# A change to a kernel

A Trainium2 kernel in raw Bass. Each change is traced through the code before it is run; then its result is given, and at the end why.

## The inputs

From the reference program:

~~~python
kernel_name = 'mk_gnn_preln_d1_gnn_r8_b86b4c'
_drawn_inputs = setup_inputs
def setup_inputs(seed: int=0):
    np.random.seed(seed)
    _w = jnp.asarray
    def _rec_inputs():
        import jax
        import jax.numpy as jnp
        _gk = jax.random.key(seed)
        x = -0.000202 + 1 * jax.random.normal(jax.random.fold_in(_gk, 1), (12500, 64), jnp.float32)
        src = jax.random.randint(jax.random.fold_in(_gk, 2), (400000,), 0, 12500, jnp.int32)
        dst = jax.random.randint(jax.random.fold_in(_gk, 3), (400000,), 0, 12500, jnp.int32)
        _o = jnp.argsort(dst, stable=True)
        src = src[_o]
        dst = dst[_o]
        return (x, src, dst)
    x, src, dst = _rec_inputs()
    def _L0_gnn_setup():
        import jax, jax.numpy as jnp
        import numpy as np
        N = 12500
        E = 150000
        D = 64
        L = 3
        key = jax.random.key(seed)
        ks = jax.random.split(key, 8)
        s = 1.0 / np.float32(np.sqrt(D))
        x = jax.random.normal(ks[0], (N, D), jnp.float32)
        edge_index = jax.random.randint(ks[1], (2, E), 0, N, dtype=jnp.int32)
        W1 = jax.random.normal(ks[2], (L, D, D), jnp.float32) * s
        b1 = jnp.zeros((L, D), jnp.float32)
        W2 = jax.random.normal(ks[3], (L, D, D), jnp.float32) * s
        b2 = jnp.zeros((L, D), jnp.float32)
        Wf = jax.random.normal(ks[4], (D, D), jnp.float32) * s
        bf = jnp.zeros((D,), jnp.float32)
        return {'x': x, 'edge_index': edge_index, 'W1': W1, 'b1': b1, 'W2': W2, 'b2': b2, 'Wf': Wf, 'bf': bf}
    _L0_gnn_all = _L0_gnn_setup()
    _L0_gnn_in = {k: v for k, v in _L0_gnn_all.items() if k in ('W1', 'b1', 'W2', 'b2', 'Wf', 'bf')}
    del _L0_gnn_all
    return {'x': x, 'src': src, 'dst': dst, 'L0_gnn_W1': _L0_gnn_in['W1'], 'L0_gnn_b1': _L0_gnn_in['b1'], 'L0_gnn_W2': _L0_gnn_in['W2'], 'L0_gnn_b2': _L0_gnn_in['b2'], 'L0_gnn_Wf': _L0_gnn_in['Wf'], 'L0_gnn_bf': _L0_gnn_in['bf']}
def setup_inputs(seed=0):
    import zlib
    import numpy as np
    out = dict(_drawn_inputs(seed))
    spreads = {'L0_gnn_b1': (0.0, 0.1), 'L0_gnn_b2': (0.0, 0.1), 'L0_gnn_bf': (0.0, 2.0)}
    factors = {'x': 119.276}
    for name, (base, spread) in spreads.items():
        noise = np.random.default_rng([zlib.crc32(name.encode()), seed]).standard_normal(out[name].shape)
        drawn = base * np.exp(spread * noise) if base else spread * noise
        out[name] = jnp.asarray(drawn.astype(out[name].dtype))
    for name, factor in factors.items():
        out[name] = (out[name] * factor).astype(out[name].dtype)
    return out
~~~

## The kernel

This version passes the check below. Parts that the changes do not touch are left out, as marked.

~~~python
from contextlib import ExitStack
import numpy as np
import concourse.bass as bass
# ... lines 4 to 10 stand in the diff
P = 128
N, D, L, E = 12500, 64, 3, 400000
KT = -(-N // P)
# ... lines 14 to 21 stand in the diff
GRAN = 16
ROWS = E // GRAN
FAN = 32
TOP = -(-ROWS // FAN)
LAST_START = ROWS - WIN // GRAN
# ... lines 27 to 34 stand in the diff
ROUND = 12582912.0
BIG = 1 << 24
BATCH = 2
BKEYS = BATCH * TRIO
# ... lines 39 to 53 stand in the diff
LN_SUM_TO_MEAN = 1.0 / D
def gnn_kernel(nc, x, src, dst, W1, b1, W2, b2, Wf, bf, out):
    ctx = ExitStack()
    with ctx:
        def sb(name, shape, dt):
            return ctx.enter_context(nc.sbuf_tensor(name, shape, dt))
# ... lines 60 to 66 left out
        h0_dram = scratch("h0_dram", (NP, D), F32)
        h_dram = scratch("h_dram", (NP, D), F32)
# ... lines 69 to 75 stand in the diff
        W1s = sb("W1s", [P, L, D], F32)
        W2s = sb("W2s", [D, L, D], F32)
        Wfs = sb("Wfs", [D, D], F32)
        b1s = sb("b1s", [D, L], F32)
        b2s = sb("b2s", [D, L], F32)
        b2row = sb("b2row", [P, L, D], F32)
        bfrow = sb("bfrow", [P, D], F32)
# ... lines 83 to 88 stand in the diff
        node_hi = sb("node_hi", [P, WT], F32)
        cnt = sb("cnt", [P, WT], F32)
        row = sb("row", [P, WT], F32)
        row_i = sb("row_i", [P, WT], I32)
        start_i = sb("start_i", [P, WT], I32)
# ... lines 94 to 107 stand in the diff
            if len(shape) == 2:
                v = v.rearrange("p (a b) -> p a b", a=shape[0])
            if len(shape) == 3:
                v = v.rearrange("p (a b c) -> p a b c", a=shape[0], b=shape[1])
            return v, at + n
        dst_t, at = view(0, [PC], I32, PK)
        src_t, at = view(at, [PC], I32, PK)
        pa, at = view(at, [PC], F32, PK)
        pb, at = view(at, [PC], F32, PK)
        pc, at = view(at, [PC], I32, PK)
        firsts, at = view(at, [ROWS // PK], I32, PK)
        first_i, at = view(at, [TOP], I32, 1)
        first_f, at = view(at, [TOP], F32, 1)
        keys, at = view(0, [4 * WT, KEYS], F16)
        win, end = view(at, [WT, WIN], I32)
        win_row, end = view(end, [WT, WIN], I32)
        win_rowf = win_row.bitcast(F32)
# ... lines 125 to 140 stand in the diff
        V, at = view(at, [SBC], F32, D)
        x_t, at = view(at, [SBT, D], F32)
        out_t, at = view(at, [SBT, D], F32)
        tile_h, at = view(0, [D], F32)
        tile_agg, at = view(at, [D], F32)
        tile_x, at = view(at, [D], F32)
        tile_z, at = view(at, [D], F32)
        tile_hn, at = view(at, [D], F32)
        tile_m, at = view(at, [D], F32)
        zT_g, at = view(at, [P], F32, D)
        uT_g, at = view(at, [P], F32, D)
        hT_g, at = view(at, [P], F32, D)
        vT_g, at = view(at, [P], F32, D)
        e_dst, at = view(at, [1], I32)
        e_src, at = view(at, [1], I32)
        e_to, at = view(at, [1], I32)
        e_srcf, at = view(at, [1], F32)
        e_seen, at = view(at, [1], F32)
        e_msg, at = view(at, [D], F32)
        e_agg, at = view(at, [D], F32)
        e_diag, at = view(at, [P], F32)
# ... lines 162 to 182 stand in the diff
        es = [{n: sem(f"edges_{n}_{l}") for n in (
            "dst_loaded", "src_loaded", "messages", "sums", "vector", "tensor", "added")} for l in range(L)]
        counts_loaded = [sem(f"counts_loaded_{r}") for r in range(RING)]
        counts_stored = [s["counts_stored_0"], s["counts_stored_1"]]
        chain = [0]
        def link(ins, eng):
            chain[0] += 1
            ins.then_inc(s["vector_chain"], 1)
            eng.wait_ge(s["vector_chain"], chain[0])
        passed = {e: sem(f"waits_passed_{e}") for e in ("sync", "scalar", "tensor", "gpsimd")}
        def wait_alone(eng, semaphore, value):
            eng.wait_ge(semaphore, value)
            if not isinstance(value, int):
                eng.sem_inc(passed[{"SP": "sync", "Activation": "scalar", "PE": "tensor", "Pool": "gpsimd"}[eng.engine.name]], 1)
# ... lines 197 to 199 left out
        EDGE_CHUNKS = E // P
        def tiles_before(kind, l, t):
# ... lines 202 to 208 stand in the diff
                    if tile is not None:
                        with eng.Fori(0, KT - 1) as i:
# ... lines 211 to 216 left out
        def _(sp):
# ... lines 218 to 238 left out
            sp.wait_ge(s["h0_made"], 1)
# ... lines 240 to 268 stand in the diff
                    if l == L - 1:
                        load_x(i)
# ... lines 271 to 288 stand in the diff
                n = TAIL if isinstance(i, int) else P
                sp.dma_start(tile_h, (h0_dram if l <= 0 else h_dram)[rows, :]).then_inc(gs["loaded"], 16)
                if l >= 0:
                    sp.dma_start(tile_agg, agg_dram[rows, :]).then_inc(gs["loaded"], 16)
# ... lines 293 to 315 left out
        def _(pool):
            nc.gpsimd.memset(msg[:, KT - 1, :], 0.0).then_inc(s["x_padded"], 1)
            pool.wait_ge(s["x_padded"], 1)
            pool.dma_start(msg[:, 0:KT - 1, :], x[0:(KT - 1) * P, :].rearrange("(k p) d -> p k d", p=P)).then_inc(
# ... lines 320 to 336 stand in the diff
            pool.wait_ge(s["firsts_stored"], 32)
            for t in range(WT):
# ... lines 339 to 347 left out
            pool.wait_ge(s["h0_kept"], -(-KT // 4))
            pool.wait_ge(s["keys_kept"], WT)
# ... lines 350 to 356 stand in the diff
                            [P, KEYS, 2])).then_inc(s["keys_copied"], 1)
                if not first:
                    pool.wait_ge(s["hidden0_done"], i)
                nc.gpsimd.tensor_copy(hS[:], hT[0:D, ds(i * 2 * P, 2 * P)]).then_inc(s["h_copied"], 1)
# ... lines 361 to 363 left out
            for l in range(L):
                pool.wait_ge(s["peak_made"], l + 1)
                nc.gpsimd.partition_all_reduce(scal[:, l, 1:2], scal[:, l, 0:1], P, bass.bass_isa.ReduceOp.max).then_inc(
                    s["peak_shared"], 1)
                if l == L - 1:
# ... lines 369 to 375 stand in the diff
            def edges(l):
# ... lines 377 to 391 left out
        def _(dve):
            v = nc.vector
            dve.wait_ge(s["dst_loaded"], 16)
            v.tensor_copy(firsts, dst_t.rearrange("p (c g) -> p c g", g=GRAN)[:, :, 0]).then_inc(s["firsts_made"], 1)
            dve.wait_ge(s["src_loaded"], 16)
# ... lines 397 to 408 stand in the diff
            v.tensor_copy(first_f, first_i).then_inc(s["tops_cast"], 1)
# ... lines 410 to 443 left out
            v.tensor_scalar(start_i[:], row[:], float(LAST_START), None, ALU.min).then_inc(s["starts_found"], 1)
            dve.wait_ge(s["windows_gathered"], 16 * WT)
            link(v.tensor_scalar(win_row, win, LO_BITS, None, ALU.arith_shift_right), dve)
            link(v.tensor_scalar(win, win, (1 << LO_BITS) - 1, None, ALU.bitwise_and), dve)
# ... lines 448 to 462 stand in the diff
                    last = v.tensor_copy(trio[OVER:P, :, :, 2], over[OVER:P, :, :, 1])
                last.then_inc(s["keys_kept"], 1)
            dve.wait_ge(s["keys_kept"], WT)
            def hot_tile(i, first):
                def compare_keys(out, width, key):
                    v_shape = [P, BKEYS, width // 2, 2]
                    return v.tensor_tensor(
# ... lines 470 to 490 stand in the diff
            dve.wait_ge(s["h0_stored"], 16)
# ... lines 492 to 502 stand in the diff
                v.tensor_reduce(c[0], peak[:, 0:peaks], AX.X, ALU.max).then_inc(s["peak_made"], 1)
                dve.wait_ge(s["peak_shared"], l + 1)
# ... lines 505 to 508 left out
                v.tensor_scalar(c[5], c[4], 2.0 ** 14, None, ALU.mult).then_inc(s["scale_made"], 1)
                for n in range(SPLIT):
                    t = slice(n * SBT, (n + 1) * SBT)
# ... lines 512 to 561 stand in the diff
            v.tensor_tensor(good_i[:], good[0:1, 2:3], good[0:1, 3:4], ALU.mult).then_inc(s["verdict"], 1)
            def tile(l, i):
                if l == -1 and isinstance(i, int):
                    v.memset(msg[:], 0.0).then_inc(gs["zeros_made"], 1)
# ... lines 566 to 603 left out
        def _(act):
# ... lines 605 to 607 left out
            for n in range(-(-KT // 4)):
                w = min(4, KT - 4 * n) * P
                act.wait_ge(s["h0_turned"], n + 1)
                last = a.copy(hT[0:D, n * 4 * P:n * 4 * P + w], ps[0:D, 2 + n % 2, 0:w])
# ... lines 612 to 626 stand in the diff
                        a.activation(uS[:], ps[0:D, 6, 0:2 * P], ACT.Relu, bias=b1s[:, 0:1]).then_inc(
                            s["hidden0_kept"], 1)
            keep_tile(0, True)
            with act.Fori(1, BUILD) as i:
                keep_tile(i, False)
            def epilogue(l, i):
                g = i + l * SB
                for b in range(SBB):
                    act.wait_ge(s["u_done"], g * SBB + b + 1)
                    a.activation(U[:, b * NB:(b + 1) * NB], ps[0:D, 4 + b % 2, 0:NB], ACT.Relu,
                                 bias=b1s[:, l:l + 1]).then_inc(s["u_kept"], 1)
# ... lines 638 to 646 stand in the diff
                    act.wait_ge(s["v_done"], g * SBB + b + 1)
                    a.activation(V[:, b * NB:(b + 1) * NB], ps[0:D, 4 + b % 2, 0:NB], ACT.Relu,
                                 bias=b1s[:, l + 1:l + 2]).then_inc(s["v_kept"], 1)
# ... lines 650 to 660 left out
            def tile(l, i):
# ... lines 662 to 670 left out
                if l < L - 1:
                    act.wait_ge(gs["tensor"], pe_before + (2 if l == -1 else 5))
                    a.activation(vT_g, ps[0:D, 4, 0:P], relu, bias=b1s[:, l + 1:l + 2]).then_inc(gs["scalar"], 1)
            general(act, tile, None)
# ... lines 675 to 681 stand in the diff
                last = t.matmul(ps[:, j, 0:half], ones[0:1, :], first_f[:, j * half:(j + 1) * half], start=True, stop=True)
            last.then_inc(s["tops_spread"], 1)
            pe.wait_ge(s["h0_made"], 1)
            for n in range(-(-KT // 4)):
# ... lines 686 to 689 left out
                last.then_inc(s["h0_turned"], 1)
            pe.wait_ge(s["keys_made"], 1)
            for n in range(WT):
# ... lines 693 to 699 stand in the diff
            pe.wait_ge(s["weights_loaded"], 16 * 8)
# ... lines 701 to 729 stand in the diff
                        for k in range(2):
                            last = t.matmul(ps[:, 7, k * D:(k + 1) * D], uS[:, k * P:(k + 1) * P], W2s[:, 0, :],
                                            start=True, stop=True)
                        last.then_inc(s["message0_done"], 1)
            multiply_tile(0, True)
            with pe.Fori(1, BUILD) as i:
                multiply_tile(i, False)
            def mlp_stage(l, i, n):
# ... lines 738 to 761 left out
                else:
# ... lines 763 to 769 left out
                    for k in range(7):
                        c = (7 * w + k) * P
                        last = t.matmul(ps[:, 6 + w, k * D:(k + 1) * D], frm[:, c:c + P], weights, start=True, stop=True)
                    last.then_inc(s["m_done"], 1)
# ... lines 774 to 789 stand in the diff
                    if c < CH - 1:
                        last.then_inc(s["counts_used"], 1)
# ... lines 792 to 843 left out
~~~

## The check

Each version is built for the chip and then run in the instruction-level simulator with its race detector on. The run must end, and the outputs must be finite and agree with the reference within bounds. A version can fail by a data race, a semaphore race, a deadlock, NaN or inf, wrong values, a read of memory that it has not written, or a refusal by the build. The simulator fills memory that was never written with NaN and refuses most reads of bytes that still belong to an earlier tile.

## Change 1, to the kernel above

~~~diff
--- before.py
+++ after.py
@@ -4,7 +4,7 @@
 from concourse import mybir
 from concourse.alu_op_type import AluOpType as ALU
 F32, F16, F8 = mybir.dt.float32, mybir.dt.float16, mybir.dt.float8e4
-I32, U8 = mybir.dt.int32, mybir.dt.uint8
+I32, U16, U8 = mybir.dt.int32, mybir.dt.uint16, mybir.dt.uint8
 ACT = mybir.ActivationFunctionType
 AX = mybir.AxisListType
 ds = bass.ds
@@ -14,8 +14,10 @@
 NP = KT * P
 TAIL = N - (KT - 1) * P
 GN = 4
+HALF = NP // 2
+HALF_T = KT // 2
 HI = P // GN
-LO = NP // HI
+LO = HALF // HI
 TG = P // GN
 MAIN, OVER = 128, 64
 WIN = MAIN + OVER
@@ -27,8 +29,10 @@
 WT = -(-KT * TG // P)
 PAIRS = TG // 2
 TRIO = 3
-KEYS = 2 * PAIRS * TRIO
-COUNT_UNIT = 16.0
+KINDS = 3
+KEYS = KINDS * PAIRS * TRIO
+NIBBLE = 16
+COUNT_UNIT = 2.0 ** -9
 LO_BITS = 9
 PK = 100
 PC = E // PK
@@ -39,15 +43,19 @@
 HOTS = 4
 PSLOTS = 3
 BUILD = KT // 2
-IPAIRS = 2 * PAIRS
+TB = PAIRS // BATCH
+IB = 2 * TB
+HIST = BATCH * LO
 NB = 448
 SBB = 4
 SBC = NB * SBB
+SBH = SBC // 2
 SBT = SBC // P
 SB = NP // SBC
 CK = 7
 CH = KT // CK
 RING = 4
+WIDE = 2
 SLOT_LOADS = [len(range(s, CH, RING)) for s in range(RING)]
 SPLIT = SB
 EPS = 1e-5
@@ -69,7 +77,7 @@
         m_dram = scratch("m_dram", (NP, D), F32)
         agg_dram = scratch("agg_dram", (NP, D), F32)
         counts_rows = counts_dram.rearrange("k g p n -> (k g p n)").rearrange(
-            "(c k r s) -> c r k s", k=CK, r=P, s=NP)
+            "(c k r s) -> c r k s", k=CK, r=P, s=HALF)
         hT = sb("hT", [P, NP], F32)
         msg = sb("msg", [P, KT, D], F32)
         parts = sb("parts", [P, KT, P], F16)
@@ -83,6 +91,7 @@
         ident = sb("ident", [P, P], F32)
         ident16 = sb("ident16", [P, P], F16)
         ones = sb("ones", [P, P], F32)
+        ones16 = sb("ones16", [P, 2], F16)
         iota = sb("iota", [P, LO], F16)
         node_i = sb("node_i", [P, WT], I32)
         node = sb("node", [P, WT], F32)
@@ -94,14 +103,13 @@
         stat = sb("stat", [P, 4, KT], F32)
         peak = sb("peak", [P, BUILD], F32)
         scal = sb("scal", [P, L, 8], F32)
-        finite = sb("finite", [P, SBB * SB], F32)
         good = sb("good", [P, 4], F32)
         good_i = sb("good_i", [1, 1], I32)
         pad_i = sb("pad_i", [1, TOP * FAN - ROWS], I32)
         ARENA = 95232
         arena = sb("arena", [P, ARENA], U8)
         def view(at, shape, dt, rows=P):
-            size = {F32: 4, I32: 4, F16: 2, F8: 1}[dt]
+            size = {F32: 4, I32: 4, F16: 2, U8: 1}[dt]
             n = size * int(np.prod(shape))
             assert at % 4 == 0 and at + n <= ARENA
             v = arena[0:rows, at:at + n].bitcast(dt)
@@ -125,16 +133,20 @@
         fan, end = view(end, [WT, FAN], I32)
         fan_f, _ = view(at, [WT, FAN], F32)
         compare, _ = view(at, [TOP], F32)
-        col_key, end = view(ARENA - 4 * WT * 2 * P, [WT, 2 * P], F16)
+        col_key, end = view(ARENA - 2 * KINDS * WT * 2 * P, [WT, 2 * P], F16)
         row_key, end = view(end, [WT, 2 * P], F16)
+        weight, end = view(end, [WT, 2 * P], F16)
+        assert end <= ARENA
         hot_c, at = view(at, [HOTS, BKEYS, LO], F16)
         hot_r, at = view(at, [HOTS, BKEYS, P], F16)
-        stage, at = view(at, [2 * TG, LO], F8)
-        assert at <= ARENA - 2 * WT * 2 * P
+        hot_w, at = view(at, [HOTS, BKEYS, P], F16)
+        stage, at = view(at, [2 * TG, LO], U8)
         key_now = sb("key_now", [P, 2, KEYS, 2], F16)
         hS = sb("hS", [D, 2 * P], F32)
         uS = sb("uS", [D, 2 * P], F32)
-        ring, at = view(0, [RING, CK * SBC], F8)
+        row_edges, _ = view(ARENA - 2 * BUILD * IB * 2 * BATCH, [BUILD * IB, 2 * BATCH], F16)
+        ring, at = view(0, [RING, CK * SBH], U8)
+        spread, at = view(at, [WIDE, 2, CK * SBH], U8)
         zP, at = view(at, [SBC], F32)
         U, at = view(at, [SBC], F32, D)
         hN, at = view(at, [SBC], F32, D)
@@ -162,21 +174,19 @@
         e_same, at = view(at, [P], F32)
         e_before, at = view(at, [P], F32)
         below, at = view(at, [P], F32)
-        in_key, _ = view(0, [WT, WIN], F32)
-        zero_zP = sb("zero_zP", [P, NB], F32)
         ps = ctx.enter_context(nc.psum_tensor("ps", [P, 8, 512], F32))
         s = {n: sem(n) for n in (
             "dst_loaded", "src_loaded", "x_loaded", "weights_loaded", "constants_made", "pad_made", "x_padded",
             "firsts_made", "firsts_stored", "tops_loaded", "tops_cast", "tops_spread",
             "packed_made", "packed_stored", "rows_found", "fans_gathered", "starts_found", "windows_gathered",
             "vector_chain", "variance_made", "root_made", "h0_made", "h0_stored", "h0_turned", "h0_kept", "h_zeroed",
-            "keys_made", "keys_turned", "keys_kept", "keys_copied", "hots_made", "pair_multiplied", "pair_kept",
+            "keys_made", "keys_turned", "keys_kept", "keys_copied", "rows_made", "hots_made", "batch_multiplied", "batch_kept",
             "counts_stored_0", "counts_stored_1",
             "h_copied", "hidden0_done", "hidden0_kept", "message0_done", "message_kept",
-            "peak_found", "finite_found", "peak_made", "peak_shared", "scale_made", "upper_made", "parts_made",
-            "counts_used", "sums_done", "sums_read", "u_done", "u_kept", "h_done", "h_kept", "h_saved",
+            "peak_found", "peak_made", "peak_shared", "scale_made", "upper_made", "parts_made",
+            "counts_unpacked", "counts_used", "sums_done", "sums_read", "u_done", "u_kept", "h_done", "h_kept", "h_saved",
             "v_done", "v_kept", "m_done", "m_kept", "x_again", "out_done", "out_made", "out_read", "out_stored",
-            "zeros_made", "good_made", "good_shared", "verdict",
+            "good_made", "good_shared", "verdict",
         )}
         gs = {n: sem("general_" + n) for n in (
             "tensor", "scalar", "vector", "loaded", "stored", "zeros_made", "agg_cleared", "below_made")}
@@ -202,7 +212,7 @@
             each = TILE_SIGNALS[kind]
             return t * each[l + 1] + KT * sum(each[:l + 1])
         def general(eng, tile, edges):
-            eng.wait_ge(s["verdict"], 2)
+            eng.wait_ge(s["verdict"], 1)
             fine = eng.value_load(good_i[0:1, 0:1], min_val=0, max_val=1)
             with eng.If(fine < 1):
                 for l in range(-1, L):
@@ -240,29 +250,27 @@
             sp.dma_start(h0_dram.rearrange("(k p) d -> p k d", p=P), msg[:]).then_inc(s["h0_stored"], 16)
             with sp.Fori(0, BUILD) as i:
                 for u in range(2):
-                    wait_alone(sp, s["pair_kept"], i * IPAIRS + (u + 1) * PAIRS)
+                    wait_alone(sp, s["batch_kept"], i * IB + (u + 1) * TB)
                     sp.dma_start(counts_dram[ds(i * 2 + u, 1)].rearrange("k g p n -> p (k g) n"),
-                                 stage[:, u * TG:(u + 1) * TG, :].bitcast(U8)).then_inc(counts_stored[u], 16)
+                                 stage[:, u * TG:(u + 1) * TG, :]).then_inc(counts_stored[u], 16)
             sp.wait_ge(counts_stored[0], 16 * BUILD)
             sp.wait_ge(counts_stored[1], 16 * BUILD)
-            sp.wait_ge(s["verdict"], 1)
             def load_stretch(sbase, l, first):
                 g = sbase + l * SB
                 for c in range(CH):
                     r = c % RING
                     if c >= RING:
-                        wait_alone(sp, s["counts_used"], g * (CH - 1) + (c - RING + 1))
+                        wait_alone(sp, s["counts_unpacked"], g * CH + (c - RING + 1))
                     elif not first:
                         before = max(k for k in range(CH) if k % RING == r)
-                        if before == CH - 1:
-                            wait_alone(sp, s["sums_done"], g * SBB)
-                        else:
-                            wait_alone(sp, s["counts_used"], g * (CH - 1) + (before + 1 - (CH - 1)))
-                    sp.dma_start(ring[:, r, :].rearrange("p (k n) -> p k n", k=CK).bitcast(U8),
-                                 counts_rows[c][:, :, ds(sbase * SBC, SBC)]).then_inc(counts_loaded[r], 16)
+                        wait_alone(sp, s["counts_unpacked"], g * CH + (before + 1 - CH))
+                    sp.dma_start(ring[:, r, :].rearrange("p (k n) -> p k n", k=CK),
+                                 counts_rows[c][:, :, ds(sbase * SBH, SBH)]).then_inc(counts_loaded[r], 16)
             def load_x(sbase):
-                sp.dma_start(x_t, x[ds((sbase - 1) * SBC, SBC), :].rearrange("(k p) d -> p k d", p=P)).then_inc(
-                    s["x_again"], 16)
+                for w in range(2):
+                    sp.dma_start(x_t[:, 7 * w:7 * w + 7, :],
+                                 x[ds((sbase - 1) * SBH + w * HALF, SBH), :].rearrange("(k p) d -> p k d", p=P)).then_inc(
+                        s["x_again"], 16)
             for l in range(L):
                 load_stretch(0, l, l == 0)
                 with sp.Fori(1, SB) as i:
@@ -271,18 +279,22 @@
                     load_stretch(i, l, False)
                     if l == L - 1:
                         wait_alone(sp, s["out_made"], 2 * i)
-                        sp.dma_start(out[ds((i - 1) * SBC, SBC), :].rearrange("(k p) d -> p k d", p=P), out_t).then_inc(
-                            s["out_stored"], 16)
+                        for w in range(2):
+                            sp.dma_start(out[ds((i - 1) * SBH + w * HALF, SBH), :].rearrange("(k p) d -> p k d", p=P),
+                                         out_t[:, 7 * w:7 * w + 7, :]).then_inc(s["out_stored"], 16)
             sp.wait_ge(s["out_made"], 2 * (SB - 1))
-            last = (SB - 1) * SBC
-            sp.dma_start(x_t[:, 0:SBT - 1, :], x[last:last + (SBT - 1) * P, :].rearrange("(k p) d -> p k d", p=P)).then_inc(
-                s["x_again"], 16)
-            sp.dma_start(x_t[0:TAIL, SBT - 1, :], x[last + (SBT - 1) * P:N, :]).then_inc(s["x_again"], 16)
+            last = (SB - 1) * SBH
+            pieces = [(slice(0, 7), last, P), (slice(7, SBT - 1), last + HALF, P), (slice(SBT - 1, SBT), (KT - 1) * P, TAIL)]
+            for t, at, n in pieces:
+                rows = (t.stop - t.start - 1) * P + n
+                sp.dma_start(x_t[0:n, t, :], x[at:at + rows, :].rearrange("(k p) d -> p k d", p=n)).then_inc(
+                    s["x_again"], 16)
             sp.wait_ge(s["out_made"], 2 * SB)
-            sp.dma_start(out[last:last + (SBT - 1) * P, :].rearrange("(k p) d -> p k d", p=P),
-                         out_t[:, 0:SBT - 1, :]).then_inc(s["out_stored"], 16)
-            sp.dma_start(out[last + (SBT - 1) * P:N, :], out_t[0:TAIL, SBT - 1, :]).then_inc(s["out_stored"], 16)
-            sp.wait_ge(s["out_stored"], 16 * (SB + 1))
+            for t, at, n in pieces:
+                rows = (t.stop - t.start - 1) * P + n
+                sp.dma_start(out[at:at + rows, :].rearrange("(k p) d -> p k d", p=n), out_t[0:n, t, :]).then_inc(
+                    s["out_stored"], 16)
+            sp.wait_ge(s["out_stored"], 16 * (2 * (SB - 1) + 3))
             sp.wait_ge(s["h0_stored"], 16)
             def tile(l, i):
                 rows = ds(i * P, P)
@@ -320,17 +332,18 @@
                 s["x_loaded"], 16)
             pool.dma_start(msg[0:TAIL, KT - 1, :], x[(KT - 1) * P:N, :]).then_inc(s["x_loaded"], 16)
             nc.gpsimd.memset(pad_i[:], BIG).then_inc(s["pad_made"], 1)
+            nc.gpsimd.memset(ones16[:], 1.0).then_inc(s["constants_made"], 1)
             nc.gpsimd.memset(ones[:], 1.0).then_inc(s["constants_made"], 1)
             nc.gpsimd.iota(iota[:], pattern=[[1, LO]], base=0, channel_multiplier=0,
                            allow_small_or_imprecise_dtypes=True).then_inc(s["constants_made"], 1)
             nc.gpsimd.iota(node_i[:], pattern=[[GN * P, WT]], base=0, channel_multiplier=GN).then_inc(
                 s["constants_made"], 1)
-            pool.wait_ge(s["constants_made"], 3)
+            pool.wait_ge(s["constants_made"], 4)
             nc.gpsimd.affine_select(out=ident[:], in_=ones[:], compare_op=ALU.is_equal, fill=0.0, base=0,
                                     pattern=[[-1, P]], channel_multiplier=1).then_inc(s["constants_made"], 1)
-            pool.wait_ge(s["constants_made"], 4)
+            pool.wait_ge(s["constants_made"], 5)
             nc.gpsimd.tensor_copy(ident16[:], ident[:]).then_inc(s["constants_made"], 1)
-            pool.wait_ge(s["constants_made"], 5)
+            pool.wait_ge(s["constants_made"], 6)
             nc.gpsimd.memset(hT[D:P, :], 0.0).then_inc(s["h_zeroed"], 1)
             pool.wait_ge(s["h_zeroed"], 1)
             pool.wait_ge(s["rows_found"], 1)
@@ -350,7 +363,7 @@
             def copy_h(i, first):
                 for u in range(2):
                     if not first:
-                        pool.wait_ge(s["hots_made"], (i * 2 + u - 1) * (PAIRS // BATCH))
+                        pool.wait_ge(s["hots_made"], (i * 2 + u - 1) * TB)
                     nc.gpsimd.tensor_copy(
                         key_now[:, u, :, :],
                         keys[:, ds(i * 2 + u, 1), :].rearrange("p a k -> p (a k)").unsqueeze(2).to_broadcast(
@@ -369,7 +382,9 @@
                     break
                 with pool.Fori(0, SB) as i:
                     pool.wait_ge(s["h_kept"], (i + l * SB) * SBB + SBB)
-                    nc.gpsimd.tensor_copy(hT[0:D, ds(i * SBC, SBC)], hN).then_inc(s["h_saved"], 1)
+                    for w in range(2):
+                        nc.gpsimd.tensor_copy(hT[0:D, ds(i * SBH + w * HALF, SBH)], hN[:, w * SBH:(w + 1) * SBH]).then_inc(
+                            s["h_saved"], 1)
             pool.wait_ge(s["good_made"], 1)
             nc.gpsimd.partition_all_reduce(good[:, 2:4], good[:, 0:2], P, bass.bass_isa.ReduceOp.add).then_inc(
                 s["good_shared"], 1)
@@ -397,12 +412,12 @@
             link(v.tensor_scalar(pa, src_t, 1.0 / LO, -0.5 + 1.0 / 1024, ALU.mult, ALU.add), dve)
             link(v.tensor_scalar(pb, pa, ROUND, ROUND, ALU.add, ALU.subtract), dve)
             link(v.scalar_tensor_tensor(pc, pb, -float(LO), src_t, ALU.mult, ALU.add), dve)
-            link(v.scalar_tensor_tensor(src_t, dst_t, float(HI), pb, ALU.mult, ALU.add), dve)
-            v.tensor_scalar(dst_t, src_t, LO_BITS, None, ALU.logical_shift_left).then_inc(s["vector_chain"], 1)
-            chain[0] += 1
-            dve.wait_ge(s["vector_chain"], chain[0])
+            link(v.tensor_scalar(pa, src_t, float(HALF), HI - 0.5, ALU.is_ge, ALU.mult), dve)
+            link(v.tensor_tensor(pb, pb, pa, ALU.subtract), dve)
+            link(v.scalar_tensor_tensor(pa, dst_t, float(HI), pb, ALU.mult, ALU.add), dve)
+            link(v.tensor_scalar(dst_t, pa, float(1 << LO_BITS), None, ALU.mult), dve)
             v.tensor_tensor(pc, dst_t, pc, ALU.bitwise_or).then_inc(s["packed_made"], 1)
-            dve.wait_ge(s["constants_made"], 3)
+            dve.wait_ge(s["constants_made"], 4)
             link(v.tensor_copy(node[:], node_i[:]), dve)
             link(v.tensor_scalar(node_hi[:], node[:], float(HI), None, ALU.mult), dve)
             dve.wait_ge(s["tops_loaded"], 16)
@@ -448,15 +463,19 @@
             link(v.tensor_tensor(win_rowf, win_row, node_hi[:].unsqueeze(2).to_broadcast([P, WT, WIN]),
                                  ALU.subtract), dve)
             link(v.tensor_scalar(row_key[:, :, 0:WIN], win_rowf, float(P), -1.0, ALU.min, ALU.max), dve)
+            link(v.tensor_scalar(win_rowf, win, float(1 << (LO_BITS - 1)), NIBBLE - 1.0, ALU.is_ge, ALU.mult), dve)
+            link(v.tensor_scalar(weight[:, :, 0:WIN], win_rowf, 1.0, None, ALU.add), dve)
+            link(v.tensor_scalar(win, win, (1 << (LO_BITS - 1)) - 1, None, ALU.bitwise_and), dve)
             link(v.tensor_copy(col_key[:, :, 0:WIN], win), dve)
-            link(v.tensor_copy(row_key[:, :, WIN:2 * P], row_key[:, :, MAIN:WIN]), dve)
+            for key in (row_key, weight):
+                link(v.tensor_copy(key[:, :, WIN:2 * P], key[:, :, MAIN:WIN]), dve)
             v.tensor_copy(col_key[:, :, WIN:2 * P], col_key[:, :, MAIN:WIN]).then_inc(s["keys_made"], 1)
             for t in range(WT):
                 dve.wait_ge(s["keys_turned"], t + 1)
                 bank = ps[:, 4 + t % 4, :].bitcast(F16).rearrange("p (a g) -> p a g", a=8)
                 to = keys[:, 4 * t:4 * t + 4, :]
-                for j in range(2):
-                    trio = to[:, :, j * (KEYS // 2):(j + 1) * (KEYS // 2)].rearrange("p k (g n) -> p k g n", n=TRIO)
+                for j in range(KINDS):
+                    trio = to[:, :, j * PAIRS * TRIO:(j + 1) * PAIRS * TRIO].rearrange("p k (g n) -> p k g n", n=TRIO)
                     v.tensor_copy(trio[:, :, :, 0:2], bank[:, 2 * j, :].rearrange("p (k g two) -> p k g two", k=4, two=2))
                     over = bank[:, 2 * j + 1, :].rearrange("p (k g two) -> p k g two", k=4, two=2)
                     v.tensor_copy(trio[0:OVER, :, :, 2], over[0:OVER, :, :, 0])
@@ -470,21 +489,26 @@
                         out.rearrange("p c (m two) -> p c m two", two=2),
                         iota[:, 0:width].rearrange("p (m two) -> p m two", two=2).unsqueeze(1).to_broadcast(v_shape),
                         key.unsqueeze(2).to_broadcast(v_shape), ALU.is_equal)
-                for q in range(0, IPAIRS, BATCH):
-                    u, slot = q // PAIRS, q // BATCH % HOTS
-                    if q % PAIRS == 0:
+                v_shape = [P, BKEYS, P // 2, 2]
+                for q in range(IB):
+                    u, slot = q // TB, q % HOTS
+                    if q % TB == 0:
                         dve.wait_ge(s["keys_copied"], i * 2 + u + 1)
-                    if not first or q >= HOTS * BATCH:
-                        dve.wait_ge(s["pair_multiplied"], i * IPAIRS + q - (HOTS - 1) * BATCH)
-                    k = q % PAIRS * TRIO
-                    compare_keys(hot_r[:, slot, :, :], P, key_now[:, u, k:k + BKEYS, :])
-                    k += KEYS // 2
-                    compare_keys(hot_c[:, slot, :, :], LO, key_now[:, u, k:k + BKEYS, :]).then_inc(s["hots_made"], 1)
-                    if q == 16:
+                    if not first or q >= HOTS:
+                        dve.wait_ge(s["batch_multiplied"], i * IB + q - HOTS + 1)
+                    k = [(n * TB + q % TB) * BKEYS for n in range(KINDS)]
+                    compare_keys(hot_r[:, slot, :, :], P, key_now[:, u, k[0]:k[0] + BKEYS, :]).then_inc(s["rows_made"], 1)
+                    compare_keys(hot_c[:, slot, :, :], LO, key_now[:, u, k[1]:k[1] + BKEYS, :])
+                    dve.wait_ge(s["rows_made"], i * IB + q + 1)
+                    v.tensor_tensor(hot_w[:, slot, :, :].rearrange("p c (m two) -> p c m two", two=2),
+                                    hot_r[:, slot, :, :].rearrange("p c (m two) -> p c m two", two=2),
+                                    key_now[:, u, k[2]:k[2] + BKEYS, :].unsqueeze(2).to_broadcast(v_shape),
+                                    ALU.mult).then_inc(s["hots_made"], 1)
+                    if q == 8:
                         dve.wait_ge(s["message0_done"], i + 1)
                         v.tensor_tensor(msg[:, ds(i * 2, 2), :], ps[:, 7, 0:2 * D].rearrange("p (k d) -> p k d", k=2),
                                         b2row[:, 0:1, :].to_broadcast([P, 2, D]), ALU.add).then_inc(s["message_kept"], 1)
-                    if q == 18:
+                    if q == 9:
                         dve.wait_ge(s["message_kept"], i + 1)
                         v.tensor_reduce(peak[:, ds(i, 1)], msg[:, ds(i * 2, 2), :].rearrange("p k d -> p (k d)"), AX.X,
                                         ALU.max, apply_absolute_value=True).then_inc(s["peak_found"], 1)
@@ -492,11 +516,10 @@
             hot_tile(0, True)
             with dve.Fori(1, BUILD) as i:
                 hot_tile(i, False)
-            dve.wait_ge(counts_stored[0], 16 * BUILD)
-            dve.wait_ge(counts_stored[1], 16 * BUILD)
-            link(v.tensor_scalar(in_key, row_key[:, :, 0:WIN], 0.0, None, ALU.is_ge), dve)
-            link(v.scalar_tensor_tensor(in_key, row_key[:, :, 0:WIN], P - 1.0, in_key, ALU.is_le, ALU.mult), dve)
-            v.tensor_reduce(good[:, 0:1], in_key, AX.XY, ALU.add).then_inc(s["verdict"], 1)
+            def judge():
+                v.tensor_reduce(good[:, 0:1], row_edges, AX.XY, ALU.add)
+                link(v.tensor_reduce(good[:, 1:2], row_edges, AX.XY, ALU.max), dve)
+                v.tensor_scalar(good[:, 1:2], good[:, 1:2], NIBBLE - 1.0, None, ALU.is_le).then_inc(s["good_made"], 1)
             def scale_and_split(l, peaks):
                 c = [scal[:, l, j:j + 1] for j in range(8)]
                 dve.wait_ge(s["peak_found"], BUILD + l * 2 * SB)
@@ -512,50 +535,73 @@
                     dve.wait_ge(s["upper_made"], l * SPLIT + n + 1)
                     v.scalar_tensor_tensor(parts[:, t, D:P], msg[:, t, :], c[5], parts[:, t, 0:D], ALU.mult,
                                            ALU.subtract).then_inc(s["parts_made"], 1)
-            def epilogue(l, i):
+            def unpack(sbase, l, c, after):
+                g = sbase + l * SB + after
+                dve.wait_ge(counts_loaded[c % RING], (g * SLOT_LOADS[c % RING] + c // RING + 1) * 16)
+                if c >= WIDE:
+                    dve.wait_ge(s["counts_used"], g * (CH - 1) + c - WIDE + 1)
+                elif not (isinstance(g, int) and g == 0):
+                    if c == WIDE - 1:
+                        dve.wait_ge(s["sums_done"], g * SBB)
+                    else:
+                        dve.wait_ge(s["counts_used"], g * (CH - 1))
+                packed = ring[:, c % RING, :].bitcast(U16)
+                v.tensor_scalar(spread[:, c % WIDE, 0, :].bitcast(U16), packed, 0x0F0F, None, ALU.bitwise_and)
+                v.tensor_scalar(spread[:, c % WIDE, 1, :].bitcast(U16), packed, 4, 0x0F0F, ALU.logical_shift_right,
+                                ALU.bitwise_and).then_inc(s["counts_unpacked"], 1)
+            def read_sums(l, i):
                 g = i + l * SB
                 for b in range(SBB):
                     dve.wait_ge(s["sums_done"], g * SBB + b + 1)
                     if l and b == 0:
-                        dve.wait_ge(s["h_saved"], l * SB)
+                        dve.wait_ge(s["h_saved"], 2 * l * SB)
                     cols = slice(b * NB, (b + 1) * NB)
                     v.scalar_tensor_tensor(zP[:, cols], ps[:, b, 0:NB], scal[:, l, 6:7],
-                                           hT[:, ds(i * SBC + b * NB, NB)], ALU.mult, ALU.add).then_inc(s["sums_read"], 1)
-                    if l == 0:
-                        dve.wait_ge(s["sums_read"], g * SBB + b + 1)
-                        v.tensor_scalar(zero_zP[:], zP[:, cols], 0.0, None, ALU.mult).then_inc(s["zeros_made"], 1)
-                        dve.wait_ge(s["zeros_made"], g * SBB + b + 1)
-                        v.tensor_reduce(finite[:, ds(i * SBB + b, 1)], zero_zP[:], AX.X, ALU.add).then_inc(
-                            s["finite_found"], 1)
-                for w in range(2):
-                    bank = ps[:, 6 + w, 0:7 * D].rearrange("p (k d) -> p k d", d=D)
-                    dve.wait_ge(s["m_done"], g * 2 + w + 1)
-                    if l < L - 1:
-                        t = ds(i * SBT + 7 * w, 7)
-                        v.tensor_tensor(msg[:, t, :], bank, b2row[:, l + 1:l + 2, :].to_broadcast([P, 7, D]),
-                                        ALU.add).then_inc(s["m_kept"], 1)
-                        dve.wait_ge(s["m_kept"], g * 2 + w + 1)
-                        v.tensor_reduce(peak[:, ds(i * 2 + w, 1)], msg[:, t, :].rearrange("p k d -> p (k d)"), AX.X,
-                                        ALU.max, apply_absolute_value=True).then_inc(s["peak_found"], 1)
-                    else:
-                        t = slice(7 * w, 7 * w + 7)
-                        if w == 0 and not (isinstance(i, int) and i == 0):
-                            dve.wait_ge(s["out_stored"], 16 * i)
-                        v.tensor_tensor(out_t[:, t, :], bank, bfrow[:].unsqueeze(1).to_broadcast([P, 7, D]),
-                                        ALU.add).then_inc(s["m_kept"], 1)
-                        dve.wait_ge(s["m_kept"], g * 2 + w + 1)
-                        dve.wait_ge(s["x_again"], 16 * i + (32 if isinstance(i, int) and i == SB - 1 else 16))
-                        v.tensor_tensor(out_t[:, t, :], out_t[:, t, :], x_t[:, t, :], ALU.add).then_inc(s["out_made"], 1)
+                                           hT[:, ds(i * SBH + b // 2 * HALF + b % 2 * NB, NB)], ALU.mult,
+                                           ALU.add).then_inc(s["sums_read"], 1)
+            def finish(l, i, w):
+                g = i + l * SB
+                bank = ps[:, 6 + w, 0:7 * D].rearrange("p (k d) -> p k d", d=D)
+                dve.wait_ge(s["m_done"], g * 2 + w + 1)
+                if l < L - 1:
+                    t = ds(i * 7 + w * HALF_T, 7)
+                    v.tensor_tensor(msg[:, t, :], bank, b2row[:, l + 1:l + 2, :].to_broadcast([P, 7, D]),
+                                    ALU.add).then_inc(s["m_kept"], 1)
+                    dve.wait_ge(s["m_kept"], g * 2 + w + 1)
+                    v.tensor_reduce(peak[:, ds(i * 2 + w, 1)], msg[:, t, :].rearrange("p k d -> p (k d)"), AX.X,
+                                    ALU.max, apply_absolute_value=True).then_inc(s["peak_found"], 1)
+                else:
+                    t = slice(7 * w, 7 * w + 7)
+                    if w == 0 and not (isinstance(i, int) and i == 0):
+                        dve.wait_ge(s["out_stored"], 32 * i)
+                    v.tensor_tensor(out_t[:, t, :], bank, bfrow[:].unsqueeze(1).to_broadcast([P, 7, D]),
+                                    ALU.add).then_inc(s["m_kept"], 1)
+                    dve.wait_ge(s["m_kept"], g * 2 + w + 1)
+                    dve.wait_ge(s["x_again"], 32 * i + (48 if isinstance(i, int) and i == SB - 1 else 32))
+                    v.tensor_tensor(out_t[:, t, :], out_t[:, t, :], x_t[:, t, :], ALU.add).then_inc(s["out_made"], 1)
+            def stretch(l, i, first, final):
+                if not first:
+                    read_sums(l, i - 1)
+                for c in range(1, CH):
+                    unpack(i, l, c, 0)
+                    if c in (8, 9) and not first:
+                        finish(l, i - 1, c - 8)
+                if not final:
+                    unpack(i, l, 0, 1)
+            dve.wait_ge(counts_stored[0], 16 * BUILD)
+            dve.wait_ge(counts_stored[1], 16 * BUILD)
+            unpack(0, 0, 0, 0)
             for l in range(L):
                 scale_and_split(l, BUILD if l == 0 else 2 * SB)
-                epilogue(l, 0)
+                stretch(l, 0, True, False)
+                if l == 0:
+                    judge()
                 with dve.Fori(1, SB - 1) as i:
-                    epilogue(l, i)
-                epilogue(l, SB - 1)
-                if l == 0:
-                    dve.wait_ge(s["finite_found"], SB * SBB)
-                    link(v.tensor_reduce(good[:, 1:2], finite[:], AX.X, ALU.add), dve)
-                    v.tensor_scalar(good[:, 1:2], good[:, 1:2], 0.0, None, ALU.is_equal).then_inc(s["good_made"], 1)
+                    stretch(l, i, False, False)
+                stretch(l, SB - 1, False, l == L - 1)
+                read_sums(l, SB - 1)
+                finish(l, SB - 1, 0)
+                finish(l, SB - 1, 1)
             dve.wait_ge(s["good_shared"], 1)
             link(v.tensor_scalar(good[:, 2:3], good[:, 2:3], float(E), None, ALU.is_equal), dve)
             link(v.tensor_scalar(good[:, 3:4], good[:, 3:4], float(P), None, ALU.is_equal), dve)
@@ -612,15 +658,18 @@
                 last.then_inc(s["h0_kept"], 1)
             act.wait_ge(s["weights_loaded"], 16 * 8)
             def keep_tile(i, first):
-                for q in range(IPAIRS):
-                    u, j, slot = q // PAIRS, q % PAIRS, q % PSLOTS
-                    if j == 0 and not first:
-                        act.wait_ge(counts_stored[u], i * 16)
-                    wait_alone(act, s["pair_multiplied"], i * IPAIRS + q + 1)
-                    g = u * TG + 2 * j
-                    a.activation(stage[:, g:g + 2, :], ps[:, 2 * slot:2 * slot + 2, 0:LO], ACT.Copy, scale=COUNT_UNIT,
-                                 saturate=False).then_inc(s["pair_kept"], 1)
-                    if q == 6:
+                for q in range(IB):
+                    slot = q % PSLOTS
+                    if q % TB == 0 and not first:
+                        act.wait_ge(counts_stored[q // TB], i * 16)
+                    wait_alone(act, s["batch_multiplied"], i * IB + q + 1)
+                    g = q * 2 * BATCH
+                    a.activation(stage[:, g:g + 2 * BATCH, :].rearrange("p (pair k) n -> p k pair n", k=2),
+                                 ps[:, 2 * slot:2 * slot + 2, 0:BATCH * LO].rearrange("p k (pair n) -> p k pair n", n=LO),
+                                 ACT.Copy)
+                    a.activation(row_edges[:, ds(i * IB + q, 1), :].rearrange("p a (pair k) -> p k (a pair)", k=2),
+                                 ps[:, 2 * slot:2 * slot + 2, HIST:HIST + BATCH], ACT.Copy).then_inc(s["batch_kept"], 1)
+                    if q == 3:
                         act.wait_ge(s["hidden0_done"], i + 1)
                         if not first:
                             act.wait_ge(s["message0_done"], i)
@@ -638,9 +687,9 @@
                 for b in range(SBB):
                     act.wait_ge(s["h_done"], g * SBB + b + 1)
                     if b == 0 and l < L - 1 and not (isinstance(i, int) and g == 0):
-                        act.wait_ge(s["h_saved"], g)
+                        act.wait_ge(s["h_saved"], 2 * g)
                     if b == 0 and l == L - 1:
-                        act.wait_ge(s["h_saved"], (L - 1) * SB)
+                        act.wait_ge(s["h_saved"], 2 * (L - 1) * SB)
                     a.activation(hN[:, b * NB:(b + 1) * NB], ps[0:D, 4 + b % 2, 0:NB], ACT.Identity,
                                  bias=b2s[:, l:l + 1]).then_inc(s["h_kept"], 1)
                 for b in range(SBB if l < L - 1 else 0):
@@ -675,7 +724,7 @@
         @block.tensor
         def _(pe):
             t = nc.tensor
-            pe.wait_ge(s["constants_made"], 5)
+            pe.wait_ge(s["constants_made"], 6)
             pe.wait_ge(s["tops_cast"], 1)
             half = TOP // 2
             for j in range(2):
@@ -693,7 +742,7 @@
                 if n >= 4:
                     pe.wait_ge(s["keys_kept"], n - 3)
                 bank = ps[:, 4 + n % 4, :].bitcast(F16).rearrange("p (a g) -> p a g", a=8)
-                for j, key in enumerate((row_key, col_key)):
+                for j, key in enumerate((row_key, col_key, weight)):
                     for k in range(2):
                         last = t.transpose(bank[:, 2 * j + k, :], key[:, n, k * P:(k + 1) * P], ident16[:])
                 last.then_inc(s["keys_turned"], 1)
@@ -701,29 +750,32 @@
             pe.wait_ge(s["h0_kept"], -(-KT // 4))
             pe.wait_ge(s["keys_kept"], WT)
             def multiply_tile(i, first):
-                for q in range(IPAIRS):
-                    hot, base, slot = q // BATCH % HOTS, q % BATCH * TRIO, q % PSLOTS
-                    if q % BATCH == 0:
-                        wait_alone(pe, s["hots_made"], i * (IPAIRS // BATCH) + q // BATCH + 1)
+                for q in range(IB):
+                    hot, slot = q % HOTS, q % PSLOTS
+                    wait_alone(pe, s["hots_made"], i * IB + q + 1)
                     if q >= PSLOTS:
-                        wait_alone(pe, s["pair_kept"], i * IPAIRS + q - PSLOTS + 1)
+                        wait_alone(pe, s["batch_kept"], i * IB + q - PSLOTS + 1)
                     elif not first:
-                        before = max(k for k in range(IPAIRS) if k % PSLOTS == slot)
-                        wait_alone(pe, s["pair_kept"], i * IPAIRS + before + 1 - IPAIRS)
-                    for k in range(2):
-                        prod = ps[:, 2 * slot + k, 0:LO]
+                        before = max(k for k in range(IB) if k % PSLOTS == slot)
+                        wait_alone(pe, s["batch_kept"], i * IB + before + 1 - IB)
+                    for n in range(2 * BATCH):
+                        pair, k = n // 2, n % 2
                         half = slice(k * OVER, (k + 1) * OVER)
-                        t.matmul(prod, hot_r[:, hot, base + k, :], hot_c[:, hot, base + k, :], start=True, stop=False)
-                        last = t.matmul(prod, hot_r[half, hot, base + 2, :], hot_c[half, hot, base + 2, :], start=False,
-                                        stop=True)
-                    last.then_inc(s["pair_multiplied"], 1)
-                    if q == 4:
+                        main, over = pair * TRIO + k, pair * TRIO + 2
+                        prod = ps[:, 2 * slot + k, pair * LO:(pair + 1) * LO]
+                        t.matmul(prod, hot_w[:, hot, main, :], hot_c[:, hot, main, :], start=True, stop=False)
+                        t.matmul(prod, hot_w[half, hot, over, :], hot_c[half, hot, over, :], start=False, stop=True)
+                        count = ps[:, 2 * slot + k, HIST + pair:HIST + pair + 1]
+                        t.matmul(count, hot_r[:, hot, main, :], ones16[:, 0:1], start=True, stop=False)
+                        last = t.matmul(count, hot_r[half, hot, over, :], ones16[half, 0:1], start=False, stop=True)
+                    last.then_inc(s["batch_multiplied"], 1)
+                    if q == 2:
                         wait_alone(pe, s["h_copied"], i + 1)
                         if not first:
                             wait_alone(pe, s["hidden0_kept"], i)
                         t.matmul(ps[0:D, 6, 0:2 * P], W1s[0:D, 0, :], hS[:], start=True, stop=True).then_inc(
                             s["hidden0_done"], 1)
-                    if q == 12:
+                    if q == 6:
                         wait_alone(pe, s["hidden0_kept"], i + 1)
                         if not first:
                             wait_alone(pe, s["message_kept"], i)
@@ -774,16 +826,15 @@
             def multiply_stretch(l, i, first):
                 g = i + l * SB
                 for c in range(CH):
-                    r = c % RING
-                    wait_alone(pe, counts_loaded[r], (g * SLOT_LOADS[r] + c // RING + 1) * 16)
+                    wait_alone(pe, s["counts_unpacked"], g * CH + c + 1)
                     for k in range(c * CK, (c + 1) * CK):
                         if first and k % SBT == 0:
                             pe.wait_ge(s["parts_made"], l * SPLIT + k // SBT + 1)
                         for b in range(SBB):
                             if k == 0 and not (isinstance(i, int) and g == 0):
                                 wait_alone(pe, s["sums_read"], g * SBB + b + 1 - SBB)
-                            at = (k % CK) * SBC + b * NB
-                            last = t.matmul(ps[:, b, 0:NB], parts[:, k, :], ring[:, r, at:at + NB], start=k == 0,
+                            at = (k % CK) * SBH + b % 2 * NB
+                            last = t.matmul(ps[:, b, 0:NB], parts[:, k, :], spread[:, c % WIDE, b // 2, at:at + NB].bitcast(F8), start=k == 0,
                                             stop=k == KT - 1)
                             if k == KT - 1:
                                 last.then_inc(s["sums_done"], 1)
~~~

### Trace

1. Hunks, in order.
 - Constants: HALF=6272, HALF_T=49, LO=196, KEYS=144, TB=8, IB=16, HIST=392, SBH=896, COUNT_UNIT=2^-9.
 - SBUF: `ones16` added; `finite` and `zero_zP` removed.
 - Arena: `weight`, `hot_w`, `row_edges`, `spread` added; `keys` grows, so everything after it moves.
 - Semaphores: `rows_made`, `batch_*`, `counts_unpacked` added; `verdict` drops to one signal.
 - SP: stores, ring loads, x and out cut in halves. Pool: constants count, `copy_h`, `hT` saves.
 - DVE: packing, keys, hot tiles, `judge`, `unpack`, `stretch`. ACT: u8 `stage`, `row_edges`. PE: batched products plus count columns, `spread` operand.

2. Packing. `pb` is floor(src/196), 0..63. `pc` is computed before `pb` changes. For src ≥ 6272, `pa` = 31.5, so `pb` becomes hi+0.5. (dst·32+hi+0.5)·512 sets bit 8. Below 400000 with a half, fp32 is exact, and scaling by 512 stays exact. The column needs 196 < 256, bits 0..7. Arithmetic is right.

3. Nibbles. Weight is 1 or 16, so a cell is low + 16·high. Both stay ≤15 if the row count is ≤15, which `judge` tests; rows average one edge. Read as float8e4, 0..7 are subnormals n·2^-9 and 8..15 are also n·2^-9. COUNT_UNIT matches; the scale line is left out.

4. PSUM in the build. Columns 0..391 plus 392, 393 fit a 512-column bank. Do two start flags collide? `start=True` clears the bank's bits, but each group's `stop=True` matmul is issued before the next group starts in that bank. The Trainium skill's PSUM page says matmul writes land in issue order. Each bank sees only its own `half`, so no mixed half tiles. Closed.

5. Slots in the build. Hot slot at q=4, i=0 waits `batch_multiplied` ≥ 1; at i=1, q=0 it waits 13, the batch q=12. PSUM slot at i=1, q=0: before=15, wait 16. ACT covers g=4q..4q+3, the last 60..63 of 64. `hot_w` reads `hot_r` after `rows_made` reaches i·16+q+1. Key offsets n·48+6(q%8) match the three kinds. `key_now[:,u]` is rewritten after (2i+u-1)·8 hots. Deadlock at q=2, 3, 6, 8? PE q=2 gives hidden0, ACT q=3 keeps it, PE q=6 consumes it, DVE q=8 takes the message. No cycle.

6. Arena, before tiles. `keys` takes 100·144·2=28800 bytes, previously 19200. Then `win` 28800..48000, `win_row` 48000..67200, `fan` 67200..70400. `col_key` starts at 95232-38400=56832, `row_key` 69632, `weight` 82432..95232.
 - `col_key` lies over `win_row`. Is `win_row` dead? `weight` is made from `win_rowf` under `link`, then `col_key` is copied from `win`. Dead by then.
 - `row_key` covers the last 768 bytes of `fan`, after the windows are gathered. Safe in order.

7. Arena, the first phase. `dst_t` 0, `src_t` 16000, `pa` 32000, `pb` 48000, `pc` 64000..80000, on PK=100 partitions. `fan` was at 57600..60800, inside `pb`, which only DVE touches. It is now at 67200..70400, inside `pc`. `pc` is the output of `.then_inc(s["packed_made"], 1)`, the packed words that a DMA stores to DRAM, signalled by `packed_stored`. The gathers of `fan` write there. What orders them after the store's read?

8. Pool before the first gather. The printed lines are `pool.wait_ge(s["rows_found"], 1)`, then `pool.wait_ge(s["firsts_stored"], 32)`, then `for t in range(WT):`. No wait on `packed_stored` stands between. `firsts_stored` concerns the firsts and pad. `rows_found` comes from DVE after `tops_loaded` and the compares. DVE issued `packed_made` earlier, which says the words were produced, not that the store has read them. Transitively, `tops_loaded` would help only if the tops load followed a wait on `packed_stored`; its input is the firsts, available long before `pc`. SP's lines 218 to 238, DVE's 410 to 443 and Pool's 339 to 347 are left out, so an additional wait cannot be excluded. The window gather reads the packed words and is where that wait is required; the fan gather needs only the firsts. The Trainium skill's DMA page states that two DMAs are not ordered by queue, only by a completion semaphore. The suspicion stays open toward a race between the store's read of `pc` and the gather's write of `fan`.

9. Later arena. `hot_c` 28800, `hot_r` 38208, `hot_w` 44352, `stage` 50496..63040. `stage` over `col_key`, and `row_edges` 88960..95232 over `weight`, are written by ACT after `batch_multiplied`, so after the transposes. Ring 0..25088, `spread` to 50176, `zP` 57344, `U` 64512, `hN` 71680, `V` 78848, `x_t` 82432, `out_t` 86016, below 88960. `row_edges` survives until `judge`; all 784 rows are written.

10. Unpack. c=2 waits counts_used g·13+1, chunk 0. c=0 of the next stretch waits g·13, chunk 12; c=1 waits sums_done g·4, chunk 13. SP's reuse for c=4 waits g·14+1; across stretches slot 0 waits for chunk 12, value g·14-1. `0x0F0F` masks act on 16-bit pairs, legal bit operations. PE stretch g starts after `read_sums` of g-1, while chunk 0 is already unpacked. `finish` at c=8 and 9 depends on where PE runs `mlp_stage`, which is left out.

11. Outputs. x_again reaches 32·6+48=240 and out_stored 16·15=240. Final pieces: 5376..6272, 11648..12416, 12416..12500. h_saved waits double with two saves per stretch. The removed SP `verdict` wait guarded `in_key`, which is removed too. `constants_made` counts 4, 5, 6 agree with the added memset.

12. Weighing. The arithmetic, slot counts and later overlays hold. The growth of `keys` pushes `fan` onto `pc` while its store may be in flight, and no printed wait orders the gather after it. This is met early, in the setup. The lesser risk is the hidden PE schedule against `finish`. The forecast is a data race at `fan`, with doubt because the remaining waits are not printed.

Verdict before the run: it fails with a data race (chance of passing: 41 in 100).

### Result

The version passed the check.

## Why change 1 passed

A near version failed with a data race:

~~~text
PsumBankConflict: PSUM bank conflict (core 0): Activation READ(ps) and the earlier PE WRITE(ps) both use PSUM bank 7, partitions 0-31, and nothing orders them: the earlier instruction is PE instruction #334 and engine Activation is only synchronized with PE instructions through #315.
Prior Instruction I-4180 :  PE Matmult out=[dt.float32@ps_set+3978:[[4096, 128], [1, 1]]] in=[dt.float16@ones16_set:[[2, 128], [1, 1]], dt.float16@arena_set+19872:[[47616, 128], [1, 128]]] start_tensor_calc=True stop_tensor_calc=False tile_size=(128, 128) tile_position=(0, 0) 
[cut]
~~~

From that version to this one (the hunks that bear on the fault; 8 others are left out):

~~~diff
--- before.py
+++ after.py
@@ -46,6 +46,5 @@
 TB = PAIRS // BATCH
 IB = 2 * TB
-MESSAGES = 2 * P
-HIST = 3 * P
+HIST = BATCH * LO
 NB = 448
 SBB = 4
@@ -672,10 +667,12 @@
                     a.activation(stage[:, g:g + 2 * BATCH, :].rearrange("p (pair k) n -> p k pair n", k=2),
                                  ps[:, 2 * slot:2 * slot + 2, 0:BATCH * LO].rearrange("p k (pair n) -> p k pair n", n=LO),
-                                 ACT.Copy).then_inc(s["batch_kept"], 1)
+                                 ACT.Copy)
+                    a.activation(row_edges[:, ds(i * IB + q, 1), :].rearrange("p a (pair k) -> p k (a pair)", k=2),
+                                 ps[:, 2 * slot:2 * slot + 2, HIST:HIST + BATCH], ACT.Copy).then_inc(s["batch_kept"], 1)
                     if q == 3:
                         act.wait_ge(s["hidden0_done"], i + 1)
                         if not first:
                             act.wait_ge(s["message0_done"], i)
-                        a.activation(uS[:], ps[0:D, 7, 0:2 * P], ACT.Relu, bias=b1s[:, 0:1]).then_inc(
+                        a.activation(uS[:], ps[0:D, 6, 0:2 * P], ACT.Relu, bias=b1s[:, 0:1]).then_inc(
                             s["hidden0_kept"], 1)
             keep_tile(0, True)
@@ -771,6 +766,5 @@
                         t.matmul(prod, hot_w[:, hot, main, :], hot_c[:, hot, main, :], start=True, stop=False)
                         t.matmul(prod, hot_w[half, hot, over, :], hot_c[half, hot, over, :], start=False, stop=True)
-                        column = HIST + q * BATCH + pair
-                        count = ps[:, 7 - k, column:column + 1]
+                        count = ps[:, 2 * slot + k, HIST + pair:HIST + pair + 1]
                         t.matmul(count, hot_r[:, hot, main, :], ones16[:, 0:1], start=True, stop=False)
                         last = t.matmul(count, hot_r[half, hot, over, :], ones16[half, 0:1], start=False, stop=True)
@@ -780,5 +774,5 @@
                         if not first:
                             wait_alone(pe, s["hidden0_kept"], i)
-                        t.matmul(ps[0:D, 7, 0:2 * P], W1s[0:D, 0, :], hS[:], start=True, stop=True).then_inc(
+                        t.matmul(ps[0:D, 6, 0:2 * P], W1s[0:D, 0, :], hS[:], start=True, stop=True).then_inc(
                             s["hidden0_done"], 1)
                     if q == 6:
@@ -787,5 +781,5 @@
                             wait_alone(pe, s["message_kept"], i)
                         for k in range(2):
-                            last = t.matmul(ps[:, 7, MESSAGES + k * D:MESSAGES + (k + 1) * D], uS[:, k * P:(k + 1) * P], W2s[:, 0, :],
+                            last = t.matmul(ps[:, 7, k * D:(k + 1) * D], uS[:, k * P:(k + 1) * P], W2s[:, 0, :],
                                             start=True, stop=True)
                         last.then_inc(s["message0_done"], 1)
~~~

The fragile place is the new row counts: PE writes them batch after batch while ACT and DVE read the hidden and message results.

Here `count = ps[:, 2 * slot + k, HIST + pair:HIST + pair + 1]` puts them at columns 392 and 393 of the batch's own bank, 0 to 5. ACT reads them after `wait_alone(act, s["batch_multiplied"], i * IB + q + 1)`. The second copy signals `batch_kept`, which PE awaits before reusing the slot. In the build loop, banks 6 and 7 hold only the hidden and message products, guarded by `hidden0_done`/`hidden0_kept` and `message0_done`/`message_kept`.

The near version wrote `ps[:, 7 - k, column:column + 1]` and also read the hidden product from bank 7. Its offset 3978 is bank 7, column 394 = 384 + 10, so q=5, pair 0, k=0. At q=5 PE needs `batch_kept` only for q=2, while ACT's hidden read follows its q=3 copy. That read is the likely other party; the message does not name its line.

The deciding rule, in the message and the Trainium skill's PSUM page, is that two engines' accesses to one bank and quadrant must be ordered even at different columns.

The pass also leaves no unordered access on `fan` and `pc`; which line orders them is not printed.

On a chip. No chip run of this version is shown, and a pass in the simulator leaves that open.

The trace in hindsight. Step 12 went wrong. Step 7 found correctly that `fan` (67200 to 70400) lies in `pc` (64000 to 80000), and step 8 rightly said that a wait in the omitted lines cannot be excluded. Step 12 then took "no printed wait" as evidence of a race, although the stretches holding the store, the tops load and the gathers were omitted. The order could equally run through `tops_loaded` or another wait, so the overlap supported only an open question, not the forecast.

Step 4 checked accumulation groups and columns inside the batch banks, but never asked which other engine reads each bank. Step 5 followed hidden0 and the message only for deadlock. The printed `ps[0:D, 6, 0:2 * P]`, `ps[:, 7, 0:2 * D]` and `q % PSLOTS` show the separation: `2 * slot + k` never exceeds 5, and the count shares the bank that `batch_kept` protects.

The arena sizes and semaphore totals recount correctly.

To carry over. When small PSUM results are added beside existing ones, list for each bank and quadrant every engine that touches it and the wait between them, since disjoint columns do not separate them. An overlap whose ordering lines are not printed is an open question, not a race.
